# A change to a kernel

A Trainium2 kernel in raw Bass. Each change is traced through the code before it is run; then its result is given, and at the end why.

## The inputs

From the reference program:

~~~python
kernel_name = 'mk_audio_tower_d1_tok_audfeat1024_r4_a0508b'
~~~

The reference program's inputs, by name, type and shape:

~~~text
x: float32 [64, 125, 256]
L0_tok_Wd: float32 [512, 512]
L0_tok_bd: float32 [512]
L0_tok_Wp: float32 [256, 512]
L0_tok_bp: float32 [256]
L0_tok_gamma: float32 [256]
L0_tok_beta: float32 [256]
L0_attn_Wq: float32 [256, 256]
L0_attn_Wk: float32 [256, 256]
L0_attn_Wv: float32 [256, 256]
L0_attn_Wo: float32 [256, 256]
L0_attn_W_down_kv: float32 [256, 64]
L0_attn_W_up_k: float32 [64, 256]
L0_attn_W_up_v: float32 [64, 256]
L0_ffn_W1: float32 [4, 256, 1024]
L0_ffn_b1: float32 [4, 1024]
L0_ffn_W2: float32 [4, 1024, 256]
L0_ffn_b2: float32 [4, 256]
L0_ffn_Wu: float32 [256, 1]
L0_ffn_bu: float32 [1]
~~~

## The kernel

This version passes the check below. Parts that the changes do not touch are left out, as marked.

~~~python
from contextlib import ExitStack
import concourse.bass as bass
from concourse import mybir
F32 = mybir.dt.float32
F32R = mybir.dt.float32r
ALU = mybir.AluOpType
ACT = mybir.ActivationFunctionType
AX = mybir.AxisListType
P = 128
CLIPS, FRAMES, D = 64, 125, 256
S = FRAMES // 2
HALF = 64
TILES = CLIPS // 2
ROWS = 2 * S
F2D = 2 * D
HEADS, DH, LAT = 16, 16, 64
QUADS, HPQ = 4, 4
FF, EXPERTS = 1024, 4
KD, KF, KT = D // P, F2D // P, FF // P
CHUNKS, TPC = 8, TILES // 8
CW = TPC * ROWS
LN_EPS = 1e-5
CLAMP = 10000.0
SCALE_INV = 16.0
LAST_LAG = 4
PEELED = 3
WCOLS = KD * FF
PREP = 2 * WCOLS // CHUNKS
def build(nc, x, Wd, bd, Wp, bp, gamma, beta, Wq, Wk, Wv, Wo, Wdown, Wupk, Wupv,
          W1, b1, W2, b2, Wu, bu, c_ident, c_decay, c_headmask, c_gate, out):
    ctx = ExitStack()
    with ctx:
        def sem(name):
            return ctx.enter_context(nc.semaphore(name))
        def sb(name, shape, dt=F32, stack=None):
            return (stack or ctx).enter_context(nc.sbuf_tensor(name, shape, dt))
        x2_hi = sb("x2_hi", [P, KD, TILES * ROWS], F32R)
        x2_lo = sb("x2_lo", [P, KD, TILES * ROWS], F32R)
# ... lines 39 to 41 left out
        ident = sb("ident_sb", [P, P])
        b12T = sb("b12T", [P, EXPERTS * KT + EXPERTS * KD])
        gate = sb("gate", [P, 2 * EXPERTS])
        logit = sb("logit", [P, TPC])
# ... lines 46 to 54 left out
        psum = ctx.enter_context(nc.psum_tensor("psum", [P, 8, 512], F32))
        scratch = resid[:, :, :].rearrange("p t d -> p (t d)")
        used = [0]
        def stage(cols):
            used[0] += cols
            return scratch[:, used[0] - cols:used[0]]
# ... lines 61 to 78 left out
        wkvd = sb("wkvd", [P, KD, LAT], stack=pa)
# ... lines 80 to 84 left out
        wu_b = sb("wu_b", [P, D], stack=pa)
# ... lines 86 to 89 left out
        xT_hi = sb("xT_hi", [P, KF, P], F32R, pa)
        xT_lo = sb("xT_lo", [P, KF, P], F32R, pa)
        ha_hi = sb("ha_hi", [P, CW], F32R, pa)
        ha_lo = sb("ha_lo", [P, CW], F32R, pa)
        hid = sb("hid", [P, F2D], stack=pa)
        y_stats = sb("y_stats", [P, 6], stack=pa)
        y_mv = sb("y_mv", [P, 2], stack=pa)
        y_ve = sb("y_ve", [P, 1], stack=pa)
        y_rstd = sb("y_rstd", [P, 1], stack=pa)
# ... lines 99 to 107 left out
        xnT = sb("xnT", [P, KD, P], stack=pa)
# ... lines 109 to 120 left out
        xn2 = sb("xn2", [P, D], stack=pa)
        logit_terms = sb("logit_terms", [P, D], stack=pa)
# ... lines 123 to 129 left out
        pb.close()
        bk_f, bk_y, bk_s, bk_h, bk_x, bk_o = (0, 5, 6), 1, 3, 5, 6, 7
        ps_xT = psum[:, bk_x, :].rearrange("p (k c) -> p k c", k=KF)
        ps_x2T = psum[:, bk_x, 0:KD * P]
        ps_xnT = psum[:, bk_x, 0:KD * P]
        ps_q = psum[:, bk_x, 0:KD * P].rearrange("p (m c) -> p m c", m=KD)
        ps_lat = psum[0:LAT, bk_x, KD * P:KD * P + P]
        ps_sc = psum[:, bk_s:bk_s + 2, 0:2 * HPQ * S]
        ps_sc_h = ps_sc.rearrange("p b (h k) -> p b h k", k=S)
        ps_pT = psum[:, bk_s:bk_s + 2, :]
        ps_h = psum[:, bk_h, :]
        ps_y = psum[:, bk_h, 0:D]
        ps_v = psum[:, bk_o, 0:D]
        ps_at = psum[:, bk_o, 0:D]
        ps_oT = psum[:, bk_o, 0:KD * P]
        ps_ye = psum[:, bk_o, 0:D]
        ps_k = psum[:, bk_o, 0:KD * P].rearrange("p (m c) -> p m c", m=KD)
        ps_pv = psum[:, bk_o, :].rearrange("p (h b e d) -> p h b e d", h=HEADS // 2, b=2, e=2)
# ... lines 148 to 153 left out
        x_turned, xT_hi_ok, xT_lo_ok, hid_sum = sem("x_turned"), sem("xT_hi_ok"), sem("xT_lo_ok"), sem("hid_sum")
        hid_ok, hid_turned, hidT_hi_ok, hidT_lo_ok = sem("hid_ok"), sem("hid_turned"), sem("hidT_hi_ok"), sem("hidT_lo_ok")
        y_sum, y_st_ok, y_mv_ok, y_ve_ok, y_rstd_ok = (sem(s) for s in ("y_sum", "y_st_ok", "y_mv_ok", "y_ve_ok", "y_rstd_ok"))
        y_normed, y_scaled, h0_ok = sem("y_normed"), sem("y_scaled"), sem("h0_ok")
        h0_st_ok, h0_mv_ok, h0_ve_ok, h0_rstd_ok = sem("h0_st_ok"), sem("h0_mv_ok"), sem("h0_ve_ok"), sem("h0_rstd_ok")
        xn_ok, xn_turned, xnT_ok, q_sum = sem("xn_ok"), sem("xn_turned"), sem("xnT_ok"), sem("q_sum")
        lat_ok, q_ok, k_sum, k_cp_ok, k_exp_ok = (sem(s) for s in ("lat_ok", "q_ok", "k_sum", "k_cp_ok", "k_exp_ok"))
        v_sum, v_ok = sem("v_sum"), sem("v_ok")
        sc_sum, sc_clipped, sc_decayed, max_ok, sc_shifted = (sem(s) for s in ("sc_sum", "sc_clipped", "sc_decayed", "max_ok", "sc_shifted"))
        probs_ok, sum_ok, inv_ok, p_turned, pT_ok = (sem(s) for s in ("probs_ok", "sum_ok", "inv_ok", "p_turned", "pT_ok"))
        pv_sum, o_ok, o_turned, oT_ok, at_sum = (sem(s) for s in ("pv_sum", "o_ok", "o_turned", "oT_ok", "at_sum"))
        h1_ok, h1_st_ok, h1_mv_ok, h1_ve_ok, h1_rstd_ok = (sem(s) for s in ("h1_ok", "h1_st_ok", "h1_mv_ok", "h1_ve_ok", "h1_rstd_ok"))
        xn2_ok, xn2_turned, x2_hi_ok, x2_lo_ok, logit_ok = (sem(s) for s in ("xn2_ok", "xn2_turned", "x2_hi_ok", "x2_lo_ok", "logit_ok"))
        g_exp, g_step, w_ok = sem("g_exp"), sem("g_step"), sem("w_ok")
        f1_sum, h_ok, h_hi_ok, h_lo_ok, f2_sum = (sem(s) for s in ("f1_sum", "h_ok", "h_hi_ok", "h_lo_ok", "f2_sum"))
        y_pad, ye_ok, ye_turned, acc_ok = sem("y_pad"), sem("ye_ok"), sem("ye_turned"), sem("acc_ok")
        we_hi_ok, we_lo_ok, stored = sem("we_hi_ok"), sem("we_lo_ok"), sem("stored")
        N_SPLIT = KF + KF // 2
        def runs(n, lag):
            return not isinstance(n, int) or 0 <= n - lag < TILES
        def wait(eng, s, n, more=0, each=1):
            if isinstance(n, int):
                count = min(n + more, TILES) * each
                if count > 0:
                    eng.wait_ge(s, count)
            else:
                eng.wait_ge(s, (n + more) * each)
        def tile_rows(t):
            return resid[:, bass.ds(t, 1), :].rearrange("p t d -> p (t d)")
        def steps(eng, step):
            for m in range(PEELED):
                for j in range(TPC):
                    step(m, j, TPC * m + j)
            with eng.Fori(PEELED, CHUNKS) as m:
                for j in range(TPC):
                    step(m, j, m * TPC + j)
            for j in range(LAST_LAG):
                step(CHUNKS, j, TILES + j)
        def ffn_in_window(m):
            return not isinstance(m, int) or m >= 2
        def older(m, age):
            return not isinstance(m, int) or m >= age
        def chunks(eng, chunk):
            chunk(0, CHUNKS - 1)
            for e in range(1, EXPERTS):
                with eng.Fori(0, CHUNKS) as c:
                    chunk(e, c)
        block = ctx.enter_context(nc.Block())
        @block.sync
        def _(sp):
            for t in range(2):
                sp.dma_start(wd_raw[:, 2 * t:2 * t + 2, :], Wd.rearrange("(a p) f -> p a f", p=P)[:, 2 * t:2 * t + 2, :]).then_inc(ld_tok, 16)
            sp.dma_start(ident[:, :], c_ident).then_inc(ld_small, 16)
            sp.dma_start(wp_raw, Wp.rearrange("(a p) f -> p a f", p=P)).then_inc(ld_tok, 16)
            sp.wait_ge(zeroed, 1)
            def load_x(n):
                if not runs(n, 0):
                    return
                wait(sp, x_turned, n)
                for half in range(2):
                    rows = x[bass.ds(2 * n + half, 1), 0:2 * S, :].rearrange("a (t j) d -> (a t) (j d)", j=2)
                    for a, b in ((0, 48), (48, S)):
                        sp.dma_start(x_sb[HALF * half + a:HALF * half + b, :], rows[a:b, :]).then_inc(x_loaded, 16)
            load_x(0)
            for row in (0, 32):
                sp.dma_start(bias_raw[row:row + 1, 0:F2D], bd.rearrange("(a d) -> a d", a=1)).then_inc(ld_bias, 16)
                sp.dma_start(bias_raw[row:row + 1, F2D:], bp.rearrange("(a d) -> a d", a=1)).then_inc(ld_bias, 16)
            for src, dst in ((Wk, wk_raw), (Wv, wv_raw), (Wdown, wdown), (Wq, wq), (Wo, wo)):
                d = dst if len(dst.shape) == 3 else dst.rearrange("p (a b) -> p a b", a=KD)
                sp.dma_start(d[:, :, :], src.rearrange("(a p) f -> p a f", p=P)).then_inc(ld_att, 16)
            sp.dma_start(wup[:, 0:D], Wupk).then_inc(ld_up, 16)
            sp.dma_start(wup[:, D:], Wupv).then_inc(ld_up, 16)
            sp.dma_start(b12_raw[0:EXPERTS * KT, :], b1.rearrange("e (f p) -> (e f) p", p=P)).then_inc(ld_b12, 16)
            sp.dma_start(b12_raw[EXPERTS * KT:EXPERTS * (KT + KD), :], b2.rearrange("e (f p) -> (e f) p", p=P)).then_inc(ld_b12, 16)
            sp.dma_start(gamma_b[:, :], gamma.partition_broadcast(P)).then_inc(ld_small, 16)
            sp.dma_start(beta_b[:, :], beta.partition_broadcast(P)).then_inc(ld_small, 16)
            sp.dma_start(wu_b[:, :], Wu.rearrange("d o -> (d o)").partition_broadcast(P)).then_inc(ld_small, 16)
            sp.dma_start(neg_bu[:, :], bu.partition_broadcast(P)).then_inc(ld_small, 16)
            sp.dma_start(decay[:, :], c_decay).then_inc(ld_small, 16)
            sp.dma_start(headmask[:, :], c_headmask).then_inc(ld_small, 16)
            sp.dma_start(gate[:, :], c_gate).then_inc(ld_small, 16)
            sp.dma_start(we_raw0.rearrange("p (k f) -> p k f", k=KD), W1[0].rearrange("(k p) f -> p k f", p=P)).then_inc(ld_we0, 16)
            def step(m, j, n):
                if isinstance(n, int) and n == 0:
                    return
                load_x(n)
                if isinstance(n, int) and n == 1:
                    sp.wait_ge(we0_lo, 1)
                    sp.dma_start(we_raw0.rearrange("p (k f) -> p k f", k=KT), W2[0].rearrange("(k p) f -> p k f", p=P)).then_inc(ld_we0, 16)
            steps(sp, step)
            sp.wait_ge(y_sum, TILES)
            for e in range(1, EXPERTS):
                if e > 1:
                    sp.wait_ge(we_lo_ok, CHUNKS * (e - 1))
                sp.dma_start(we_raw[:, 0:WCOLS].rearrange("p (k f) -> p k f", k=KD), W1[e].rearrange("(k p) f -> p k f", p=P)).then_inc(ld_we, 16)
                sp.dma_start(we_raw[:, WCOLS:].rearrange("p (k f) -> p k f", k=KT), W2[e].rearrange("(k p) f -> p k f", p=P)).then_inc(ld_we, 16)
            with sp.Fori(0, CHUNKS) as c:
                sp.wait_ge(acc_ok, c * TPC + TPC * ((EXPERTS - 1) * CHUNKS + 1))
                for half in range(2):
                    for j in range(TPC):
                        o = out[bass.ds(2 * TPC * c + (2 * j + half), 1), :, :].rearrange("a t d -> (a t) d")
                        r = resid[:, bass.ds(TPC * c + j, 1), :].rearrange("p t d -> p (t d)")
                        for a, b in ((0, 48), (48, S)):
                            sp.dma_start(o[a:b, :], r[HALF * half + a:HALF * half + b, :]).then_inc(stored, 16)
            sp.wait_ge(stored, 16 * 4 * TILES)
        @block.gpsimd
        def _(pool):
            nc.gpsimd.memset(x_sb[:, :], 0.0).then_inc(zeroed, 1)
            nc.gpsimd.memset(bias2[:, :].bitcast(F32), 0.0).then_inc(zeroed, 1)
            nc.gpsimd.memset(ones[:, :].bitcast(F32), 1.0).then_inc(zeroed, 1)
            nc.gpsimd.memset(neg_half[:, :], -0.5).then_inc(zeroed, 1)
            nc.gpsimd.memset(eps[:, :], LN_EPS).then_inc(zeroed, 1)
            nc.gpsimd.memset(probs[:, :, :], 0.0).then_inc(zeroed, 1)
            nc.gpsimd.memset(q_bd[:, :, :], 0.0).then_inc(zeroed, 1)
            nc.gpsimd.memset(v_bd[:, :, :, :, :], 0.0).then_inc(zeroed, 1)
            nc.gpsimd.memset(y_sb[:, :, :, :], 0.0).then_inc(y_pad, 1)
            pool.wait_ge(ld_small, 8 * 16)
            def rstd(n, mv, mv_ok, ve, ve_ok, r, r_ok):
                wait(pool, mv_ok, n, 1)
                nc.gpsimd.tensor_tensor(ve[:, :], mv[:, 1:2], eps[:, :], ALU.add).then_inc(ve_ok, 1)
                wait(pool, ve_ok, n, 1)
                nc.gpsimd.tensor_tensor(r[:, :], ve[:, :], neg_half[:, :], ALU.pow).then_inc(r_ok, 1)
            def pause():
                nc.gpsimd.tensor_tensor(tick[:, :], eps[:, :], eps[:, :], ALU.add)
            def step(m, j, n):
                if runs(n, 1):
                    h = tile_rows(n - 1)
                    wait(pool, y_normed, n - 1, 1)
                    pause()
                    nc.gpsimd.tensor_tensor(h, h, gamma_b[:, :], ALU.mult).then_inc(y_scaled, 1)
                    wait(pool, y_scaled, n - 1, 1)
                    pause()
                    nc.gpsimd.tensor_tensor(h, h, beta_b[:, :], ALU.add).then_inc(h0_ok, 1)
                if runs(n, 4):
                    rstd(n - 4, h1_mv, h1_mv_ok, h1_ve, h1_ve_ok, h1_rstd, h1_rstd_ok)
                if runs(n, 1):
                    rstd(n - 1, h0_mv, h0_mv_ok, h0_ve, h0_ve_ok, h0_rstd, h0_rstd_ok)
                    wait(pool, k_cp_ok, n - 1, 1)
                    wait(pool, sc_sum, n - 1)
                    nc.gpsimd.tensor_tensor(
                        k_exp[:, :, :, :],
                        k_cp[:, :, :].unsqueeze(2).broadcast_to([P, QUADS, HPQ, S]),
                        headmask[:, :].unsqueeze(1).unsqueeze(3).broadcast_to([P, QUADS, HPQ, S]),
                        ALU.mult).then_inc(k_exp_ok, 1)
                if runs(n, 0):
                    rstd(n, y_mv, y_mv_ok, y_ve, y_ve_ok, y_rstd, y_rstd_ok)
                if isinstance(n, int) and n < 2:
                    part = slice(n * WCOLS, (n + 1) * WCOLS)
                    pool.wait_ge(we0_hi, n + 1)
                    nc.gpsimd.tensor_tensor(we_lo[0][:, part], we_raw0, we_hi[0][:, part].bitcast(F32),
                                            ALU.subtract).then_inc(we0_lo, 1)
            steps(pool, step)
            for e in range(1, EXPERTS):
                with pool.Fori(0, CHUNKS) as c:
                    part = bass.ds(PREP * c, PREP)
                    pool.wait_ge(we_hi_ok, c + (CHUNKS * (e - 1) + 1))
                    nc.gpsimd.tensor_tensor(we_lo[e % 2][:, part], we_raw[:, part],
                                            we_hi[e % 2][:, part].bitcast(F32), ALU.subtract).then_inc(we_lo_ok, 1)
        @block.scalar
        def _(act):
# ... lines 314 to 328 left out
            def hidden(e, g, f, bank, hi, used):
                act.wait_ge(f1_sum, g * KT + (f + 1))
                nc.scalar.activation(psum[:, bank, 0:CW], psum[:, bank, 0:CW], ACT.Relu,
                                     bias=b12T[:, e * KT + f:e * KT + f + 1]).then_inc(h_ok, 1)
                act.wait_ge(h_ok, g * KT + (f + 1))
                if not isinstance(used, int) or used > 0:
                    act.wait_ge(f2_sum, used)
                nc.scalar.activation(hi, psum[:, bank, 0:CW], ACT.Copy).then_inc(h_hi_ok, 1)
            def expert_out(e, g):
                act.wait_ge(f2_sum, g * KT + KT)
                if not isinstance(g, int) or g > 0:
                    act.wait_ge(ye_turned, g * TPC)
                for d in range(KD):
                    col = EXPERTS * KT + e * KD + d
                    nc.scalar.activation(y_sb[:, d, :, 0:S],
                                         psum[:, bk_y + d, 0:CW].rearrange("p (b t) -> p b t", t=S), ACT.Identity,
                                         bias=b12T[:, col:col + 1]).then_inc(ye_ok, 1)
            def gate_exp(c):
                act.wait_ge(logit_ok, c * TPC + TPC)
                nc.scalar.activation(u_exp[:, :], logit[:, :], ACT.Exp, bias=neg_bu[:, 0:1], scale=-1.0).then_inc(g_exp, 1)
            def step(m, j, n):
                if runs(n, 0):
                    wait(act, x_turned, n, 1)
                    wait(act, y_sum, n)
                    nc.scalar.activation(xT_hi[:, :, :], ps_xT, ACT.Copy).then_inc(xT_hi_ok, 1)
                if runs(n, 3):
                    wait(act, p_turned, n - 3, 1)
                    wait(act, pv_sum, n - 3)
                    for b in range(2):
                        last = nc.scalar.activation(pT[:, 4 * b:4 * b + 4, :].rearrange("p h q -> p (h q)"),
                                                    ps_pT[:, b, :], ACT.Copy)
                    last.then_inc(pT_ok, 1)
                if j == 0 and older(m, 2):
                    gate_exp(m - 2)
                if ffn_in_window(m):
                    hidden(0, m - 2, 2 * j, bk_f[0], ha_hi[:, :], (m - 2) * KT + 2 * j)
                if runs(n, 0):
                    wait(act, hid_sum, n, 1)
                    wait(act, hid_turned, n)
                    nc.scalar.activation(hid[:, :], ps_h, ACT.Tanh).then_inc(hid_ok, 1)
                if ffn_in_window(m):
                    hidden(0, m - 2, 2 * j + 1, bk_f[0], ha_hi[:, :], (m - 2) * KT + (2 * j + 1))
                if runs(n, 4):
                    wait(act, xn2_turned, n - 4, 1)
                    nc.scalar.activation(
                        x2_hi[:, :, bass.ds(ROWS * (n - 4), ROWS)].rearrange("p k (b t) -> p k b t", b=2),
                        ps_x2T.rearrange("p (k b t) -> p k b t", k=KD, b=2)[:, :, :, 0:S], ACT.Copy).then_inc(x2_hi_ok, 1)
                if runs(n, 0):
                    wait(act, hid_turned, n, 1)
                    nc.scalar.activation(xT_hi[:, :, :], ps_xT, ACT.Copy).then_inc(hidT_hi_ok, 1)
                if runs(n, 2):
                    wait(act, v_sum, n - 2, 1)
                    wait(act, pv_sum, n - 2)
                    pv = ps_v.rearrange("p (h e d) -> p h e d", h=HEADS // 2, e=2)
                    for clip in range(2):
                        for par in range(2):
                            last = nc.scalar.activation(
                                v_bd[HALF * par:HALF * (par + 1), :, clip, par, :],
                                pv[HALF * clip:HALF * (clip + 1), :, par, :], ACT.Copy)
                    last.then_inc(v_ok, 1)
                    wait(act, sc_shifted, n - 2, 1)
                    nc.scalar.activation(probs[:, :, 0:S], probs[:, :, 0:S], ACT.Exp).then_inc(probs_ok, 1)
                if runs(n, 1):
                    wait(act, xn_turned, n - 1, 1)
                    wait(act, q_sum, n - 1)
                    nc.scalar.activation(xnT[:, :, :].rearrange("p k c -> p (k c)"), ps_xnT, ACT.Copy).then_inc(xnT_ok, 1)
                if runs(n, 3):
                    wait(act, o_turned, n - 3, 1)
                    wait(act, at_sum, n - 3)
                    nc.scalar.activation(oT[:, :, :].rearrange("p k c -> p (k c)"), ps_oT, ACT.Copy).then_inc(oT_ok, 1)
                if j == TPC - 1 and ffn_in_window(m):
                    expert_out(0, m - 2)
                if runs(n, 1):
                    wait(act, q_sum, n - 1, 1)
                    wait(act, v_sum, n - 1)
                    wait(act, k_sum, n - 1)
                    nc.scalar.activation(latT[:, :], ps_lat, ACT.Copy).then_inc(lat_ok, 1)
                    wait(act, sc_sum, n - 1)
                    for odd in range(2):
                        for clip in range(2):
                            last = nc.scalar.activation(
                                q_bd[HALF * clip:HALF * (clip + 1), odd::2, HALF * clip:HALF * (clip + 1)],
                                ps_q[HALF * odd:HALF * (odd + 1), :, HALF * clip:HALF * (clip + 1)], ACT.Copy)
                    last.then_inc(q_ok, 1)
                    wait(act, k_sum, n - 1, 1)
                    wait(act, k_exp_ok, n - 1)
                    for odd in range(2):
                        for clip in range(2):
                            last = nc.scalar.activation(
                                k_cp[HALF * clip:HALF * (clip + 1), odd::2, :],
                                ps_k[HALF * odd:HALF * (odd + 1), :, HALF * clip:HALF * clip + S], ACT.Copy)
                    last.then_inc(k_cp_ok, 1)
                if isinstance(n, int) and n < 2:
                    act.wait_ge(ld_we0, 16 * (n + 1))
                    nc.scalar.activation(we_hi[0][:, n * WCOLS:(n + 1) * WCOLS], we_raw0, ACT.Copy).then_inc(we0_hi, 1)
            steps(act, step)
            gate_exp(CHUNKS - 1)
            act.wait_ge(at_sum, TILES)
            act.wait_ge(xn2_turned, TILES)
            act.wait_ge(g_exp, CHUNKS)
            act.wait_ge(w_ok, CHUNKS)
            def split_next(e, c):
                part = bass.ds(PREP * c, PREP)
                act.wait_ge(ld_we, 32 * (e + 1))
                if e:
                    act.wait_ge(f2_sum, KT * CHUNKS * e)
                nc.scalar.activation(we_hi[(e + 1) % 2][:, part], we_raw[:, part], ACT.Copy).then_inc(we_hi_ok, 1)
            def chunk(e, c):
                g = c + CHUNKS * e
                for f in range(KT):
                    hidden(e, g, f, bk_f[f % 3], h_hi[:, f % 4, :], g * KT + (f - 3) if f >= 4 or e else 0)
                    if e == 0:
                        split_next(0, f)
                expert_out(e, g)
                if 0 < e < EXPERTS - 1:
                    split_next(e, c)
            chunks(act, chunk)
        @block.vector
        def _(dve):
            for k in range(N_SPLIT):
                dve.wait_ge(setup_hi, k + 1)
                if k < KF:
                    dst, hi = wdT_lo[:, k, :], wdT_hi[:, k, :]
                else:
                    two = slice(2 * (k - KF), 2 * (k - KF) + 2)
                    dst = wpT_lo[:, two, :].rearrange("p a d -> p (a d)")
                    hi = wpT_hi[:, two, :].rearrange("p a d -> p (a d)")
                nc.vector.tensor_tensor(dst, psum[:, k, :], hi.bitcast(F32), ALU.subtract).then_inc(setup_lo, 1)
            dve.wait_ge(ld_att, 5 * 16)
            nc.vector.tensor_tensor(wkv[:, :, :].rearrange("p a b -> p (a b)"), wk_raw, wv_raw, ALU.add).then_inc(wkv_sum, 1)
            dve.wait_ge(zeroed, 8)
            dve.wait_ge(ld_bias, 64)
# ... lines 461 to 469 left out
            def hidden_lo(g, f, bank, hi, lo):
                dve.wait_ge(h_hi_ok, g * KT + (f + 1))
                nc.vector.tensor_tensor(lo, psum[:, bank, 0:CW], hi.bitcast(F32), ALU.subtract).then_inc(h_lo_ok, 1)
            def add_tile(src, t, col, count):
                dve.wait_ge(ye_turned, count)
                flat = w_gate[:, :, :].rearrange("p e t -> p (e t)")
                nc.vector.scalar_tensor_tensor(out=tile_rows(t), in0=src, scalar=flat[:, bass.ds(col, 1)], in1=tile_rows(t),
                                               op0=ALU.mult, op1=ALU.add).then_inc(acc_ok, 1)
            def gate_weights(c):
                dve.wait_ge(g_exp, c + 1)
                nc.vector.tensor_scalar(u_den[:, :], u_exp[:, :], 1.0, None, ALU.add).then_inc(g_step, 1)
                dve.wait_ge(g_step, c * 3 + 2)
                nc.vector.reciprocal(u[:, :], u_den[:, :]).then_inc(g_step, 1)
                dve.wait_ge(g_step, c * 3 + 3)
                for e in range(EXPERTS):
                    last = nc.vector.tensor_scalar(w_step[:, e, :], u[:, :], gate[:, e:e + 1],
                                                   gate[:, EXPERTS + e:EXPERTS + e + 1], ALU.is_gt, ALU.mult)
                last.then_inc(g_step, 1)
                dve.wait_ge(g_step, c * 3 + 4)
                nc.vector.tensor_tensor(w_gate[:, :, bass.ds(c * TPC, TPC)], w_step[:, :, :],
                                        u[:, :].unsqueeze(1).broadcast_to([P, EXPERTS, TPC]), ALU.mult).then_inc(w_ok, 1)
            def step(m, j, n):
# ... lines 492 to 527 left out
                if runs(n, 4):
                    wait(dve, h1_rstd_ok, n - 4, 1)
                    wait(dve, xn2_turned, n - 4)
                    nc.vector.tensor_scalar(xn2[:, :], tile_rows(n - 4), h1_mv[:, 0:1], h1_rstd[:, 0:1],
                                            ALU.subtract, ALU.mult).then_inc(xn2_ok, 1)
                if runs(n, 1):
                    nc.vector.bn_aggr(h0_mv[:, :], h0_stats[:, :]).then_inc(h0_mv_ok, 1)
                if runs(n, 2):
# ... lines 536 to 539 left out
                    nc.vector.tensor_tensor(
                        probs[:, :, 0:S].rearrange("p (b h) k -> p b h k", b=2), ps_sc_h,
                        row_max[:, :].rearrange("p (b h) -> p b h", b=2).unsqueeze(3).broadcast_to([P, 2, 2 * HPQ, S]),
                        ALU.subtract).then_inc(sc_shifted, 1)
                if ffn_in_window(m):
                    hidden_lo(m - 2, 2 * j + 1, bk_f[0], ha_hi[:, :], ha_lo[:, :])
                if runs(n, 4):
                    wait(dve, xn2_ok, n - 4, 1)
                    if j == 0 and older(m, 2):
                        dve.wait_ge(g_exp, m - 1)
                    nc.vector.tensor_tensor_reduce(logit_terms[:, :], xn2[:, :], wu_b[:, :], 1.0, 0.0, ALU.mult, ALU.add,
                                                   logit[:, j:j + 1]).then_inc(logit_ok, 1)
                if runs(n, 3):
                    wait(dve, pv_sum, n - 3, 1)
                    wait(dve, inv_ok, n - 3, 1)
                    wait(dve, o_turned, n - 3)
                    for clip in range(2):
                        rows = slice(HALF * clip, HALF * (clip + 1))
# ... lines 558 to 562 left out
                if runs(n, 1):
                    wait(dve, h0_rstd_ok, n - 1, 1)
                    wait(dve, xn_turned, n - 1)
                    nc.vector.tensor_scalar(xn[:, :], tile_rows(n - 1), h0_mv[:, 0:1], h0_rstd[:, 0:1],
                                            ALU.subtract, ALU.mult).then_inc(xn_ok, 1)
                if runs(n, 4):
                    wait(dve, x2_hi_ok, n - 4, 1)
                    cols = bass.ds(ROWS * (n - 4), ROWS)
                    nc.vector.tensor_tensor(
                        x2_lo[:, :, cols].rearrange("p k (b t) -> p k b t", b=2),
                        ps_x2T.rearrange("p (k b t) -> p k b t", k=KD, b=2)[:, :, :, 0:S],
                        x2_hi[:, :, cols].rearrange("p k (b t) -> p k b t", b=2).bitcast(F32),
                        ALU.subtract).then_inc(x2_lo_ok, 1)
                if runs(n, 0):
                    wait(dve, hidT_hi_ok, n, 1)
                    nc.vector.tensor_tensor(xT_lo[:, :, :], ps_xT, xT_hi[:, :, :].bitcast(F32), ALU.subtract).then_inc(hidT_lo_ok, 1)
                if j == 1 and older(m, 2):
                    gate_weights(m - 2)
                if runs(n, 2):
                    wait(dve, probs_ok, n - 2, 1)
                    nc.vector.tensor_reduce(row_sum[:, :], probs[:, :, 0:S], AX.X, ALU.add).then_inc(sum_ok, 1)
                if runs(n, 0):
                    wait(dve, y_sum, n, 1)
                    nc.vector.bn_stats(y_stats[:, :], ps_y).then_inc(y_st_ok, 1)
                    wait(dve, y_st_ok, n, 1)
# ... lines 588 to 590 left out
                if runs(n, 0):
                    nc.vector.bn_aggr(y_mv[:, :], y_stats[:, :]).then_inc(y_mv_ok, 1)
                if runs(n, 3):
                    wait(dve, at_sum, n - 3, 1)
# ... lines 595 to 599 left out
            def add_chunk(e, before, g):
                for j in range(TPC):
                    add_tile(ps_yeT[:, j, :], before * TPC + j, g * TPC + (j - TPC), g * TPC)
            def chunk(e, c):
                g = c + CHUNKS * e
                for f in range(KT):
                    hidden_lo(g, f, bk_f[f % 3], h_hi[:, f % 4, :], h_lo[:, f % 4, :])
                    if f == 2:
                        add_chunk(e, (c + (CHUNKS - 1)) % CHUNKS, g)
# ... lines 609 to 611 left out
        def _(pe):
# ... lines 613 to 643 left out
            def split_product(dst, lhs_hi, lhs_lo, rhs_hi, rhs_lo, first, last):
                nc.tensor.matmul(dst, lhs_hi, rhs_hi, start=first, stop=False)
                nc.tensor.matmul(dst, lhs_hi, rhs_lo, start=False, stop=False)
                return nc.tensor.matmul(dst, lhs_lo, rhs_hi, start=False, stop=last)
            def first_layer(e, g, c, f, bank, free):
                if not isinstance(free, int) or free > 0:
                    pe.wait_ge(h_lo_ok, free)
                w_hi = we_hi[e % 2][:, 0:WCOLS].rearrange("p (k f) -> p k f", k=KD)
                w_lo = we_lo[e % 2][:, 0:WCOLS].rearrange("p (k f) -> p k f", k=KD)
                cols, feats = bass.ds(c * CW, CW), slice(f * P, (f + 1) * P)
                for k in range(KD):
                    last = split_product(psum[:, bank, 0:CW], w_hi[:, k, feats], w_lo[:, k, feats],
                                         x2_hi[:, k, cols], x2_lo[:, k, cols], k == 0, k == KD - 1)
                last.then_inc(f1_sum, 1)
            def second_layer(e, g, f, hi, lo):
                pe.wait_ge(h_lo_ok, g * KT + (f + 1))
                if f == 0 and (not isinstance(g, int) or g > 0):
                    pe.wait_ge(ye_ok, g * KD)
                w_hi = we_hi[e % 2][:, WCOLS:].rearrange("p (k d) -> p k d", k=KT)
                w_lo = we_lo[e % 2][:, WCOLS:].rearrange("p (k d) -> p k d", k=KT)
                for d in range(KD):
                    last = split_product(psum[:, bk_y + d, 0:CW], w_hi[:, f, d * P:(d + 1) * P], w_lo[:, f, d * P:(d + 1) * P],
                                         hi, lo, f == 0, f == KT - 1)
                last.then_inc(f2_sum, 1)
            def turn_tile(j, dst):
                for d in range(KD):
                    last = nc.tensor.transpose(dst[:, d * P:(d + 1) * P],
                                               y_sb[:, d, 2 * j:2 * j + 2, :].rearrange("p b t -> p (b t)"), ident[:, :])
                last.then_inc(ye_turned, 1)
            def step(m, j, n):
# ... lines 674 to 680 left out
                if runs(n, 0):
                    wait(pe, x_loaded, n, 1, 64)
                    wait(pe, q_ok, n - 1)
                    for k in range(KF):
                        last = nc.tensor.transpose(ps_xT[:, k, :], x_sb[:, k * P:(k + 1) * P], ident[:, :])
                    last.then_inc(x_turned, 1)
                if ffn:
                    first_layer(0, g, g, 2 * j, bk_f[0], g * KT + 2 * j)
                if runs(n, 2):
                    wait(pe, q_ok, n - 2, 1)
                    wait(pe, k_exp_ok, n - 2, 1)
                    if runs(n, 3):
                        wait(pe, pT_ok, n - 3, 1)
                    for c in range(QUADS):
                        last = nc.tensor.matmul(ps_sc[:, c // 2, (c % 2) * HPQ * S:(c % 2 + 1) * HPQ * S], q_bd[:, c, :],
                                                k_exp[:, c, :, :].rearrange("p h k -> p (h k)"), start=True, stop=True)
                    last.then_inc(sc_sum, 1)
                if older(m, 3):
                    pe.wait_ge(ye_ok, g * KD)
                    if isinstance(n, int) and n > TILES:
                        pe.wait_ge(h1_ok, n - 3)
                    else:
                        wait(pe, k_cp_ok, n - 2, 1)
                    turn_tile(j, ps_ye)
                if runs(n, 0):
                    wait(pe, xT_lo_ok, n, 1)
                    wait(pe, y_normed, n)
                    nc.tensor.matmul(ps_h, ones[:, :], bias2[:, 0:F2D], start=True, stop=False)
                    for k in range(KF):
                        last = split_product(ps_h, xT_hi[:, k, :], xT_lo[:, k, :], wdT_hi[:, k, :], wdT_lo[:, k, :],
# ... lines 711 to 715 left out
                if runs(n, 3):
                    wait(pe, pT_ok, n - 3, 1)
                    wait(pe, v_ok, n - 3, 1)
                    wait(pe, k_cp_ok, n - 2, 1)
                    if older(m, 3):
                        pe.wait_ge(acc_ok, (m - 3) * TPC + (j + 1))
# ... lines 722 to 725 left out
                if runs(n, 4):
                    wait(pe, xn2_ok, n - 4, 1)
                    if runs(n, 0):
                        wait(pe, xT_lo_ok, n, 1)
                    for k in range(KD):
                        last = nc.tensor.transpose(ps_x2T[:, k * P:(k + 1) * P], xn2[:, k * P:(k + 1) * P], ident[:, :])
                    last.then_inc(xn2_turned, 1)
                if runs(n, 0):
                    wait(pe, hid_ok, n, 1)
                    if runs(n, 4):
                        wait(pe, x2_lo_ok, n - 4, 1)
                    for k in range(KF):
                        last = nc.tensor.transpose(ps_xT[:, k, :], hid[:, k * P:(k + 1) * P], ident[:, :])
                    last.then_inc(hid_turned, 1)
                if runs(n, 2):
                    wait(pe, lat_ok, n - 2, 1)
                    wait(pe, k_cp_ok, n - 2, 1)
                    if runs(n, 3):
                        wait(pe, o_ok, n - 3, 1)
                    nc.tensor.matmul(ps_v, latT[:, :], wup[:, D:], start=True, stop=True).then_inc(v_sum, 1)
                if ffn:
                    second_layer(0, g, 2 * j + 1, ha_hi[:, :], ha_lo[:, :])
                if runs(n, 1):
                    wait(pe, xn_ok, n - 1, 1)
                    if runs(n, 0):
                        wait(pe, hidT_lo_ok, n, 1)
                    elif runs(n, 4):
                        wait(pe, x2_lo_ok, n - 4, 1)
                    for k in range(KD):
                        last = nc.tensor.transpose(ps_xnT[:, k * P:(k + 1) * P], xn[:, k * P:(k + 1) * P], ident[:, :])
                    last.then_inc(xn_turned, 1)
                if runs(n, 3):
                    wait(pe, o_ok, n - 3, 1)
                    if runs(n, 2):
                        wait(pe, v_ok, n - 2, 1)
                    for k in range(KD):
                        last = nc.tensor.transpose(ps_oT[:, k * P:(k + 1) * P],
                                                   o_sb[:, k * P // DH:(k + 1) * P // DH, :].rearrange("p h d -> p (h d)"), ident[:, :])
                    last.then_inc(o_turned, 1)
                if runs(n, 0):
                    wait(pe, hidT_lo_ok, n, 1)
                    nc.tensor.matmul(ps_y, ones[:, :], bias2[:, F2D:], start=True, stop=False)
                    for k in range(KF):
                        last = split_product(ps_y, xT_hi[:, k, :], xT_lo[:, k, :], wpT_hi[:, k, :], wpT_lo[:, k, :],
                                             False, k == KF - 1)
                    last.then_inc(y_sum, 1)
                if runs(n, 3):
                    wait(pe, oT_ok, n - 3, 1)
                    for k in range(KD):
                        last = nc.tensor.matmul(ps_at, oT[:, k, :], wo[:, k, :], start=(k == 0), stop=(k == KD - 1))
                    last.then_inc(at_sum, 1)
                if runs(n, 1):
                    wait(pe, xnT_ok, n - 1, 1)
                    for k in range(KD):
                        nc.tensor.matmul(ps_lat, wkvd[:, k, :], xnT[:, k, :], start=(k == 0), stop=(k == KD - 1))
                    for q in range(KD):
                        for k in range(KD):
                            last = nc.tensor.matmul(ps_q[:, q, :], wq[:, k, q * P:(q + 1) * P], xnT[:, k, :],
                                                    start=(k == 0), stop=(k == KD - 1))
                    last.then_inc(q_sum, 1)
                    wait(pe, lat_ok, n - 1, 1)
                    if runs(n, 3):
                        wait(pe, h1_ok, n - 3, 1)
                    elif runs(n, 2):
                        wait(pe, v_ok, n - 2, 1)
                    for q in range(KD):
                        last = nc.tensor.matmul(ps_k[:, q, :], wup[:, q * P:(q + 1) * P], latT[:, :], start=True, stop=True)
                    last.then_inc(k_sum, 1)
                if isinstance(m, int) and m == 1 and j == TPC - 1:
                    pe.wait_ge(we0_lo, 2)
            steps(pe, step)
            pe.wait_ge(h1_ok, TILES)
            pe.wait_ge(x2_lo_ok, TILES)
            pe.wait_ge(y_normed, TILES)
            def chunk(e, c):
                g = c + CHUNKS * e
                if e:
                    pe.wait_ge(we_lo_ok, CHUNKS * e)
                for f in range(3):
                    first_layer(e, g, c, f, bk_f[f], g * KT)
                turn_chunk(g)
                for f in range(KT):
                    second_layer(e, g, f, h_hi[:, f % 4, :], h_lo[:, f % 4, :])
                    if f + 3 < KT:
                        first_layer(e, g, c, f + 3, bk_f[f % 3], g * KT + (f + 1))
            def turn_chunk(g):
                pe.wait_ge(ye_ok, g * KD)
                pe.wait_ge(acc_ok, g * TPC - TPC)
                for j in range(TPC):
                    turn_tile(j, ps_yeT[:, j, :])
            chunks(pe, chunk)
            turn_chunk(CHUNKS * EXPERTS)
_INS = ['x', 'L0_tok_Wd', 'L0_tok_bd', 'L0_tok_Wp', 'L0_tok_bp', 'L0_tok_gamma', 'L0_tok_beta', 'L0_attn_Wq',
        'L0_attn_Wk', 'L0_attn_Wv', 'L0_attn_Wo', 'L0_attn_W_down_kv', 'L0_attn_W_up_k', 'L0_attn_W_up_v',
        'L0_ffn_W1', 'L0_ffn_b1', 'L0_ffn_W2', 'L0_ffn_b2', 'L0_ffn_Wu', 'L0_ffn_bu']
_OUT = (CLIPS, S, D)
def constants():
    import numpy as np
    row = np.arange(P) % HALF
    decay = np.exp(np.float32(-0.01 * 0.01) * np.abs(row[:, None] - np.arange(S)[None, :]).astype(np.float32))
    headmask = (row[:, None] // DH == np.arange(HPQ)[None, :]).astype(np.float32)
    step = (np.arange(EXPERTS)[None, :] - row[:, None]) % EXPERTS + 1
    gate = np.concatenate([np.where(step == 1, -1.0, (step - 1) / EXPERTS), 1.0 / step], axis=1)
    return {"c_ident": np.eye(P, dtype=np.float32), "c_decay": (decay / np.float32(SCALE_INV)).astype(np.float32),
            "c_headmask": headmask, "c_gate": gate.astype(np.float32)}
def kernel(**inputs):
# ... lines 832 to 838 left out
    for name in _INS + list(tables):
        a = _np.ascontiguousarray(tables[name] if name in tables else inputs[name])
        arrays[f"in_{name}_dram"] = a
        args.append(nc.dram_tensor(f"in_{name}_dram", a.shape, _mybir.dt.from_np(a.dtype), kind="ExternalInput").ap())
    args.append(nc.dram_tensor("out_0_dram", _OUT, F32, kind="ExternalOutput").ap())
# ... lines 844 to 847 left out
~~~

## The check

Each version is built for the chip and then run in the instruction-level simulator with its race detector on. The run must end, and the outputs must be finite and agree with the reference within bounds. A version can fail by a data race, a semaphore race, a deadlock, NaN or inf, wrong values, a read of memory that it has not written, or a refusal by the build. The simulator fills memory that was never written with NaN and refuses most reads of bytes that still belong to an earlier tile.

## Change 1, to the kernel above

~~~diff
--- before.py
+++ after.py
@@ -133,11 +133,12 @@
         ps_x2T = psum[:, bk_x, 0:KD * P]
         ps_xnT = psum[:, bk_x, 0:KD * P]
         ps_q = psum[:, bk_x, 0:KD * P].rearrange("p (m c) -> p m c", m=KD)
-        ps_lat = psum[0:LAT, bk_x, KD * P:KD * P + P]
+        ps_lat = psum[0:LAT, bk_o, 0:P]
         ps_sc = psum[:, bk_s:bk_s + 2, 0:2 * HPQ * S]
         ps_sc_h = ps_sc.rearrange("p b (h k) -> p b h k", k=S)
         ps_pT = psum[:, bk_s:bk_s + 2, :]
         ps_h = psum[:, bk_h, :]
+        ps_hT = psum[:, bk_h, :].rearrange("p (k c) -> p k c", k=KF)
         ps_y = psum[:, bk_h, 0:D]
         ps_v = psum[:, bk_o, 0:D]
         ps_at = psum[:, bk_o, 0:D]
@@ -158,7 +159,7 @@
         h0_st_ok, h0_mv_ok, h0_ve_ok, h0_rstd_ok = sem("h0_st_ok"), sem("h0_mv_ok"), sem("h0_ve_ok"), sem("h0_rstd_ok")
         xn_ok, xn_turned, xnT_ok, q_sum = sem("xn_ok"), sem("xn_turned"), sem("xnT_ok"), sem("q_sum")
         lat_ok, q_ok, k_sum, k_cp_ok, k_exp_ok = (sem(s) for s in ("lat_ok", "q_ok", "k_sum", "k_cp_ok", "k_exp_ok"))
-        v_sum, v_ok = sem("v_sum"), sem("v_ok")
+        v_sum, v_ok, lat_sum = sem("v_sum"), sem("v_ok"), sem("lat_sum")
         sc_sum, sc_clipped, sc_decayed, max_ok, sc_shifted = (sem(s) for s in ("sc_sum", "sc_clipped", "sc_decayed", "max_ok", "sc_shifted"))
         probs_ok, sum_ok, inv_ok, p_turned, pT_ok = (sem(s) for s in ("probs_ok", "sum_ok", "inv_ok", "p_turned", "pT_ok"))
         pv_sum, o_ok, o_turned, oT_ok, at_sum = (sem(s) for s in ("pv_sum", "o_ok", "o_turned", "oT_ok", "at_sum"))
@@ -288,6 +289,9 @@
                     rstd(n - 4, h1_mv, h1_mv_ok, h1_ve, h1_ve_ok, h1_rstd, h1_rstd_ok)
                 if runs(n, 1):
                     rstd(n - 1, h0_mv, h0_mv_ok, h0_ve, h0_ve_ok, h0_rstd, h0_rstd_ok)
+                if runs(n, 0):
+                    rstd(n, y_mv, y_mv_ok, y_ve, y_ve_ok, y_rstd, y_rstd_ok)
+                if runs(n, 1):
                     wait(pool, k_cp_ok, n - 1, 1)
                     wait(pool, sc_sum, n - 1)
                     nc.gpsimd.tensor_tensor(
@@ -295,8 +299,6 @@
                         k_cp[:, :, :].unsqueeze(2).broadcast_to([P, QUADS, HPQ, S]),
                         headmask[:, :].unsqueeze(1).unsqueeze(3).broadcast_to([P, QUADS, HPQ, S]),
                         ALU.mult).then_inc(k_exp_ok, 1)
-                if runs(n, 0):
-                    rstd(n, y_mv, y_mv_ok, y_ve, y_ve_ok, y_rstd, y_rstd_ok)
                 if isinstance(n, int) and n < 2:
                     part = slice(n * WCOLS, (n + 1) * WCOLS)
                     pool.wait_ge(we0_hi, n + 1)
@@ -347,10 +349,6 @@
                 act.wait_ge(logit_ok, c * TPC + TPC)
                 nc.scalar.activation(u_exp[:, :], logit[:, :], ACT.Exp, bias=neg_bu[:, 0:1], scale=-1.0).then_inc(g_exp, 1)
             def step(m, j, n):
-                if runs(n, 0):
-                    wait(act, x_turned, n, 1)
-                    wait(act, y_sum, n)
-                    nc.scalar.activation(xT_hi[:, :, :], ps_xT, ACT.Copy).then_inc(xT_hi_ok, 1)
                 if runs(n, 3):
                     wait(act, p_turned, n - 3, 1)
                     wait(act, pv_sum, n - 3)
@@ -358,6 +356,10 @@
                         last = nc.scalar.activation(pT[:, 4 * b:4 * b + 4, :].rearrange("p h q -> p (h q)"),
                                                     ps_pT[:, b, :], ACT.Copy)
                     last.then_inc(pT_ok, 1)
+                if runs(n, 0):
+                    wait(act, x_turned, n, 1)
+                    wait(act, y_sum, n)
+                    nc.scalar.activation(xT_hi[:, :, :], ps_xT, ACT.Copy).then_inc(xT_hi_ok, 1)
                 if j == 0 and older(m, 2):
                     gate_exp(m - 2)
                 if ffn_in_window(m):
@@ -375,7 +377,7 @@
                         ps_x2T.rearrange("p (k b t) -> p k b t", k=KD, b=2)[:, :, :, 0:S], ACT.Copy).then_inc(x2_hi_ok, 1)
                 if runs(n, 0):
                     wait(act, hid_turned, n, 1)
-                    nc.scalar.activation(xT_hi[:, :, :], ps_xT, ACT.Copy).then_inc(hidT_hi_ok, 1)
+                    nc.scalar.activation(xT_hi[:, :, :], ps_hT, ACT.Copy).then_inc(hidT_hi_ok, 1)
                 if runs(n, 2):
                     wait(act, v_sum, n - 2, 1)
                     wait(act, pv_sum, n - 2)
@@ -399,10 +401,11 @@
                 if j == TPC - 1 and ffn_in_window(m):
                     expert_out(0, m - 2)
                 if runs(n, 1):
-                    wait(act, q_sum, n - 1, 1)
+                    wait(act, lat_sum, n - 1, 1)
                     wait(act, v_sum, n - 1)
                     wait(act, k_sum, n - 1)
                     nc.scalar.activation(latT[:, :], ps_lat, ACT.Copy).then_inc(lat_ok, 1)
+                    wait(act, q_sum, n - 1, 1)
                     wait(act, sc_sum, n - 1)
                     for odd in range(2):
                         for clip in range(2):
@@ -439,9 +442,9 @@
                     hidden(e, g, f, bk_f[f % 3], h_hi[:, f % 4, :], g * KT + (f - 3) if f >= 4 or e else 0)
                     if e == 0:
                         split_next(0, f)
+                    if f == KT - 3 and 0 < e < EXPERTS - 1:
+                        split_next(e, c)
                 expert_out(e, g)
-                if 0 < e < EXPERTS - 1:
-                    split_next(e, c)
             chunks(act, chunk)
         @block.vector
         def _(dve):
@@ -544,11 +547,13 @@
                 if ffn_in_window(m):
                     hidden_lo(m - 2, 2 * j + 1, bk_f[0], ha_hi[:, :], ha_lo[:, :])
                 if runs(n, 4):
-                    wait(dve, xn2_ok, n - 4, 1)
-                    if j == 0 and older(m, 2):
-                        dve.wait_ge(g_exp, m - 1)
-                    nc.vector.tensor_tensor_reduce(logit_terms[:, :], xn2[:, :], wu_b[:, :], 1.0, 0.0, ALU.mult, ALU.add,
-                                                   logit[:, j:j + 1]).then_inc(logit_ok, 1)
+                    wait(dve, x2_hi_ok, n - 4, 1)
+                    cols = bass.ds(ROWS * (n - 4), ROWS)
+                    nc.vector.tensor_tensor(
+                        x2_lo[:, :, cols].rearrange("p k (b t) -> p k b t", b=2),
+                        ps_x2T.rearrange("p (k b t) -> p k b t", k=KD, b=2)[:, :, :, 0:S],
+                        x2_hi[:, :, cols].rearrange("p k (b t) -> p k b t", b=2).bitcast(F32),
+                        ALU.subtract).then_inc(x2_lo_ok, 1)
                 if runs(n, 3):
                     wait(dve, pv_sum, n - 3, 1)
                     wait(dve, inv_ok, n - 3, 1)
@@ -566,16 +571,14 @@
                     nc.vector.tensor_scalar(xn[:, :], tile_rows(n - 1), h0_mv[:, 0:1], h0_rstd[:, 0:1],
                                             ALU.subtract, ALU.mult).then_inc(xn_ok, 1)
                 if runs(n, 4):
-                    wait(dve, x2_hi_ok, n - 4, 1)
-                    cols = bass.ds(ROWS * (n - 4), ROWS)
-                    nc.vector.tensor_tensor(
-                        x2_lo[:, :, cols].rearrange("p k (b t) -> p k b t", b=2),
-                        ps_x2T.rearrange("p (k b t) -> p k b t", k=KD, b=2)[:, :, :, 0:S],
-                        x2_hi[:, :, cols].rearrange("p k (b t) -> p k b t", b=2).bitcast(F32),
-                        ALU.subtract).then_inc(x2_lo_ok, 1)
+                    wait(dve, xn2_ok, n - 4, 1)
+                    if j == 0 and older(m, 2):
+                        dve.wait_ge(g_exp, m - 1)
+                    nc.vector.tensor_tensor_reduce(logit_terms[:, :], xn2[:, :], wu_b[:, :], 1.0, 0.0, ALU.mult, ALU.add,
+                                                   logit[:, j:j + 1]).then_inc(logit_ok, 1)
                 if runs(n, 0):
                     wait(dve, hidT_hi_ok, n, 1)
-                    nc.vector.tensor_tensor(xT_lo[:, :, :], ps_xT, xT_hi[:, :, :].bitcast(F32), ALU.subtract).then_inc(hidT_lo_ok, 1)
+                    nc.vector.tensor_tensor(xT_lo[:, :, :], ps_hT, xT_hi[:, :, :].bitcast(F32), ALU.subtract).then_inc(hidT_lo_ok, 1)
                 if j == 1 and older(m, 2):
                     gate_weights(m - 2)
                 if runs(n, 2):
@@ -686,6 +689,12 @@
                     last.then_inc(x_turned, 1)
                 if ffn:
                     first_layer(0, g, g, 2 * j, bk_f[0], g * KT + 2 * j)
+                if older(m, 3):
+                    pe.wait_ge(ye_ok, g * KD)
+                    wait(pe, k_cp_ok, n - 2, 1)
+                    if isinstance(n, int) and n > TILES + 1:
+                        pe.wait_ge(h1_ok, n - 3)
+                    turn_tile(j, ps_ye)
                 if runs(n, 2):
                     wait(pe, q_ok, n - 2, 1)
                     wait(pe, k_exp_ok, n - 2, 1)
@@ -695,13 +704,6 @@
                         last = nc.tensor.matmul(ps_sc[:, c // 2, (c % 2) * HPQ * S:(c % 2 + 1) * HPQ * S], q_bd[:, c, :],
                                                 k_exp[:, c, :, :].rearrange("p h k -> p (h k)"), start=True, stop=True)
                     last.then_inc(sc_sum, 1)
-                if older(m, 3):
-                    pe.wait_ge(ye_ok, g * KD)
-                    if isinstance(n, int) and n > TILES:
-                        pe.wait_ge(h1_ok, n - 3)
-                    else:
-                        wait(pe, k_cp_ok, n - 2, 1)
-                    turn_tile(j, ps_ye)
                 if runs(n, 0):
                     wait(pe, xT_lo_ok, n, 1)
                     wait(pe, y_normed, n)
@@ -732,10 +734,8 @@
                     last.then_inc(xn2_turned, 1)
                 if runs(n, 0):
                     wait(pe, hid_ok, n, 1)
-                    if runs(n, 4):
-                        wait(pe, x2_lo_ok, n - 4, 1)
                     for k in range(KF):
-                        last = nc.tensor.transpose(ps_xT[:, k, :], hid[:, k * P:(k + 1) * P], ident[:, :])
+                        last = nc.tensor.transpose(ps_hT[:, k, :], hid[:, k * P:(k + 1) * P], ident[:, :])
                     last.then_inc(hid_turned, 1)
                 if runs(n, 2):
                     wait(pe, lat_ok, n - 2, 1)
@@ -747,10 +747,10 @@
                     second_layer(0, g, 2 * j + 1, ha_hi[:, :], ha_lo[:, :])
                 if runs(n, 1):
                     wait(pe, xn_ok, n - 1, 1)
-                    if runs(n, 0):
-                        wait(pe, hidT_lo_ok, n, 1)
-                    elif runs(n, 4):
+                    if runs(n, 4):
                         wait(pe, x2_lo_ok, n - 4, 1)
+                    elif runs(n, 0):
+                        wait(pe, xT_lo_ok, n, 1)
                     for k in range(KD):
                         last = nc.tensor.transpose(ps_xnT[:, k * P:(k + 1) * P], xn[:, k * P:(k + 1) * P], ident[:, :])
                     last.then_inc(xn_turned, 1)
@@ -776,18 +776,20 @@
                     last.then_inc(at_sum, 1)
                 if runs(n, 1):
                     wait(pe, xnT_ok, n - 1, 1)
-                    for k in range(KD):
-                        nc.tensor.matmul(ps_lat, wkvd[:, k, :], xnT[:, k, :], start=(k == 0), stop=(k == KD - 1))
                     for q in range(KD):
                         for k in range(KD):
                             last = nc.tensor.matmul(ps_q[:, q, :], wq[:, k, q * P:(q + 1) * P], xnT[:, k, :],
                                                     start=(k == 0), stop=(k == KD - 1))
+                        if q == 0:
+                            if runs(n, 3):
+                                wait(pe, h1_ok, n - 3, 1)
+                            elif runs(n, 2):
+                                wait(pe, v_ok, n - 2, 1)
+                            for k in range(KD):
+                                lat = nc.tensor.matmul(ps_lat, wkvd[:, k, :], xnT[:, k, :], start=(k == 0), stop=(k == KD - 1))
+                            lat.then_inc(lat_sum, 1)
                     last.then_inc(q_sum, 1)
                     wait(pe, lat_ok, n - 1, 1)
-                    if runs(n, 3):
-                        wait(pe, h1_ok, n - 3, 1)
-                    elif runs(n, 2):
-                        wait(pe, v_ok, n - 2, 1)
                     for q in range(KD):
                         last = nc.tensor.matmul(ps_k[:, q, :], wup[:, q * P:(q + 1) * P], latT[:, :], start=True, stop=True)
                     last.then_inc(k_sum, 1)
~~~

### Trace

1. The hunks in order.
 - `ps_lat` moves from bank 6 (`bk_x`, columns 256-383) to bank 7 (`bk_o`, columns 0-127). New `ps_hT` is all of bank 5 (`bk_h`), shared with `ps_h` and `ps_y`. New semaphore `lat_sum`.
 - Pool: `rstd(n, y_*)` moves ahead of the `k_exp` product.
 - Act: the `xT_hi` copy moves after the `pT` copy; the `hidT` copy reads `ps_hT`; `latT` waits on `lat_sum`, with the `q_sum` wait after it; `split_next` moves into the f loop at f = 5.
 - Dve: `x2_lo` and the logit reduction swap places; `xT_lo` reads `ps_hT`.
 - PE: `turn_tile` moves before the scores; the hid transposes write bank 5 without the `x2_lo_ok` wait; the xn transposes wait on `x2_lo_ok`, else `xT_lo_ok`; the latent matmuls sit between q = 0 and q = 1, with the `h1_ok`/`v_ok` wait ahead of them.

2. Bank 5 in step n. PE writes `ps_h`; act's Tanh reads it and raises `hid_ok`; PE waits `hid_ok` n+1 and transposes into `ps_hT`. Act copies after `hid_turned`, dve subtracts after `hidT_hi_ok`, and PE waits `hidT_lo_ok` n+1 before `ps_y`. The next `ps_h` waits `y_normed` n+1. `hid_turned` still orders the hid buffer. Shapes: KF*P = 512, one full bank, and [P, KF, P] matches. Is `bk_f` bank 5 used in the window? The window uses `bk_f[0]` = 0 only, and the later phase waits `y_normed` TILES. Bank 5 is ordered.

3. Bank 6 in step n. x transposes of tile n come first. `xT_hi` is read by act and `ps_xT` by dve to make `xT_lo`; that first dve subtraction lies in left-out lines, with `xT_lo_ok` as its signal. Then the x2 transposes wait `xT_lo_ok` n+1. Act reads `ps_x2T`, dve subtracts, `x2_lo_ok`. The xn transposes wait `x2_lo_ok` n-3 when n >= 4, else `xT_lo_ok`. At n = 32, 33..35, runs(n,4) holds and n = 32 takes the first branch. Then `ps_xnT` is read after `xn_turned`, and q matmuls wait `xnT_ok`. The next x transposes wait `q_ok` n, which covers the `ps_q` reads. `ps_q` spans columns 0-255.
 Does anything overwrite bank 6 while `x2_lo` reads it? Previously the hid transposes were next and waited `x2_lo_ok`; now xn is next and waits. At n = 33..35 x2 transposes need the previous `ps_q` to be read: n = 33 follows `ps_q` of tile 31, written in step 32. The x2 transposes in step 33 wait only `xn2_ok` 30 in print, but scores in step 33 wait `q_ok` n-2 = 31 → 32. Ordered.

4. Bank 6 between q groups: q = 0 writes columns 0-127 with start, and q = 1 does columns 128-255 with start, sequential groups. The latent is in bank 7, so start there clears bits only of bank 7. What is open in bank 7 then? `ps_at` is closed before. `ps_lat` finishes before `ps_k` starts.

5. Bank 7 order on PE in step n: `ps_ye` (m >= 3), then PV, `ps_v`, `ps_oT`, `ps_at`, `ps_lat`, `ps_k`. `ps_lat` needs `ps_at` of n-3 read: `h1_ok` n-2 is awaited, moved ahead of it. With n = 2, `v_ok` 1 is waited. With n = 1, nothing earlier is in bank 7 in print. `ps_k` needs `ps_lat` read: `lat_ok`. The act order `lat_sum`, copy, `lat_ok` closes this, and latT overwriting is covered by `v_sum` and `k_sum`.
 Does `ps_k` still follow `h1_ok`? Yes, through the earlier PE wait. Next `ps_ye` in step n waits `k_cp_ok` n-1 (tile n-2's count), i.e. `ps_k` of step n-1 read.

6. Tail for `ps_ye`: `wait(pe, k_cp_ok, n - 2, 1)` clips to 32. At n = 32, count 31, and step 31's `ps_k` is tile 30, count 31: correct. At n = 33, count 32: step 32's `ps_k`, tile 31. At n = 34, step 33 ends with `ps_at` of tile 30, as runs(33,1) is false; the `h1_ok` wait for n > 33 is n-3 = 31, tiles 0-30. At n = 35, 32. Old code used `n > TILES`; at n = 33 `h1_ok` 30 was needed for tile 29, written in step 32, but `ps_k` of step 32 already follows `h1_ok` 30. Correct.

7. Is the `acc_ok` read of `ps_ye` before PV still guarding? PV waits `acc_ok` (m-3)*TPC+j+1 in left-partial code. The turn now precedes scores. In between PE does scores (banks 3-4), `ps_h`, `p_turned`. Dve's accumulation lies in left-out lines 492-527; its place relative to other dve waits decides any cycle. Before, dve could not meet `ye_turned` until after the scores, so an earlier signal only helps. But the turn now waits `ye_ok` g*KD before the scores; `ye_ok` for g = m-2 means chunk m-3's output, issued by act at the end of m-1, j = 3. That act work precedes latent work of the same step; it needs `f2_sum` and no scores of step m. PE's `k_cp_ok` n-1 was waited after scores, and scores waited `k_exp_ok` n-1, which implies it. Pool `k_exp`'s own waits are `k_cp_ok` and `sc_sum` n-1 only. No cycle.

8. Pool reorder: `rstd(n, y)` now precedes `k_exp` of tile n-1. It waits `y_mv_ok` n+1, which comes from `y_sum` n+1 and PE progress in step n. `k_exp` n-1 is used in step n+1's scores. PE in step n through `y_sum` needs `hidT_lo_ok`, `xn_ok`, `o_ok`, `v_ok` n-1: none is tile n-1's `k_exp`. But act's `k_cp` waits `k_exp_ok` n-1, i.e. tile n-2's, done in pool step n-1. Dve up to `y_mv` needs `h0_rstd_ok`, given earlier by pool. No cycle.

9. Act reorder: `pT` for n-3 waits `p_turned` n-2, then `xT_hi`. Where does PE raise `p_turned`? In lines 674-680 or 711-715, partly unseen. Scores in step n, before `ps_h`, wait `pT_ok` n-2, and `ps_pT` shares banks 3-4 with scores, so `p_turned` for n-3 must precede the scores, before `xT_lo_ok` is waited in print. At 674-680 it fits. For n >= 32 the scores wait likewise at 33. Could it sit at 711-715? Then scores waiting `pT_ok` n-2 would already hang in the passing kernel. So it is in 674-680.

10. Dve: `x2_lo` now waits `x2_hi_ok` n-3, before `o_sb` and `xn`. Act's `x2_hi` follows hidden(2j+1), whose `f2_sum` use needs hidden_lo(2j), and `hid` Tanh; PE's x2 transposes need `pT_ok`, `v_ok` n-2, `xn2_ok`, `xT_lo_ok`, and `acc_ok` before PV. Hidden_lo(2j+1) precedes `x2_lo` on dve. Does PE's PV before x2 need dve's `o_ok` n-2? `v` waits `o_ok` n-2, after x2 and hid transposes. PE reaches x2 without needing anything later on dve, since `xn2` is earlier. The logit is later: act's `gate_exp(m-2)` at j = 0 waits `logit_ok` (m-2)*4+4 = 4m-4: through step 4m-1, earlier. dve at j = 0 waits `g_exp` m-1, from that same step's `gate_exp`. Fine. Does `xn2` get overwritten before logit reads? Same engine, next step; the next `xn2` write follows dve's own wait on `h1_ok`, raised by its h1 add after the logit, with `xn2_turned` covering PE's read.

11. Latent on act: `lat_sum` wait then `ps_lat` copy; PE's q = 0 precedes and `h1_ok` n-2 comes from dve's `at_sum` work, previously also awaited before `ps_k`. Dve's h1 add waits `at_sum`, needing act's `oT`, earlier. No cycle. `split_next` at f = 5 for e = 1, 2 writes `we_hi[(e+1)%2]`, used by expert e-1; the wait `f2_sum` KT*CHUNKS*e covers its last reads, since PE layers precede. Its `we_hi_ok` count per chunk is unchanged. For e = 1, chunk 0: at f = 5, `hidden` has waited `f2_sum` 64+2, so it is satisfied. Pool's `we_lo` write follows `we_hi_ok` and so the same fact. `ld_we` 32*(e+1) waits sync, which waits `we_lo_ok` 8*(e-1)... for e+1 = 2 it is `we_lo_ok` 8, met in phase e = 0. Fine.

12. Every followed access has a line. The riskiest is `ps_lat` in bank 7 over `ps_at`, closed by the moved `wait(pe, h1_ok, n - 3, 1)`; next is `ps_hT` over `ps_h`, closed by `hid_ok`. The residue is unseen dve lines 492-527. The forecast is a pass.

Verdict before the run: it passes the check (chance of passing: 82 in 100).

### Result

The version passed the check.

## Why change 1 passed

A near version failed with a data race:

~~~text
PsumBankConflict: PSUM bank conflict (core 0): Activation READ(psum) and the earlier PE WRITE(psum) both use PSUM bank 7, partitions 0-31, and nothing orders them: the earlier instruction is PE instruction #2912 and engine Activation is only synchronized with PE instructions through #2896.
Prior Instruction I-5539 :  PE Matmult out=[dt.float32@psum_set+3712:[[4096, 128], [1, 128]]] in=[dt.float32@ident_sb_set:[[128, 128], [1, 128]], dt.float32@y_sb_set+640:[[1024, 128], [1, 128]]] start_tensor_calc=True stop_tensor_calc=True is_transpose=True tile_size=(128, 128) tile_position=(0, 0)  update:S[ye_turned]++1
[cut]
~~~

From that version to this one:

~~~diff
--- before.py
+++ after.py
@@ -692,8 +692,7 @@
                 if older(m, 3):
                     pe.wait_ge(ye_ok, g * KD)
-                    if isinstance(n, int) and n > TILES:
+                    wait(pe, k_cp_ok, n - 2, 1)
+                    if isinstance(n, int) and n > TILES + 1:
                         pe.wait_ge(h1_ok, n - 3)
-                    else:
-                        wait(pe, k_cp_ok, n - 2, 1)
                     turn_tile(j, ps_ye)
                 if runs(n, 2):
~~~

The easiest break is the moved `turn_tile(j, ps_ye)`, which writes PSUM bank 7 ahead of the scores. At n = 33 the bank's last use is step 32's `ps_k` for tile 31, which Activation copies into `k_cp`. In the kernel before the change, the turn came after the scores, whose `wait(pe, k_exp_ok, n - 2, 1)` asks for 32; Pool makes `k_exp` only after `k_cp_ok` 32, so that copy was done. Moving the turn drops this cover.

The near version kept `if isinstance(n, int) and n > TILES:` with the `k_cp_ok` wait under `else`. At n = 33 it waited only for `h1_ok` 30, which says nothing of that copy. The message fits: the PE write at `psum_set+3712` is 7*512+128, and `y_sb_set+640` is d = 1, j = 1, the j of n = 33. The Activation read is cut from the message, but in the printed code only the `ps_k` copy of step 32 fits: for Activation's other reads of bank 7 in that step PE has already waited on `v_ok`, `oT_ok` and `lat_ok`, and the wait that the repair adds is the one that this copy raises.

Here `wait(pe, k_cp_ok, n - 2, 1)` is unconditional and asks for 32 at n = 33 (the clip to 32 acts only from n = 34). `h1_ok` starts at n = 34, covering `ps_at` of tile 30. The deciding rule, ordering of two engines per bank and partition group, comes from the message; the Trainium skill's PSUM page agrees that disjoint columns of one bank and quadrant still collide.

The trace in hindsight. Step 6 decided it: at n = 33 "count 32: step 32's `ps_k`, tile 31", and at n = 34 and 35 `h1_ok` 31 and 32. Step 7 adds that the scores' `k_exp_ok` wait used to imply `k_cp_ok`. Two details are false, though neither changes the verdict. Step 7 puts `p_turned` between the turn and PV, while the scores, which directly follow the turn, wait `pT_ok` n-2, so `p_turned` comes before the turn, in lines 674-680 as step 9 finds. Step 3 says that act reads `xT_hi`, while act reads `ps_xT` and writes `xT_hi`. Step 12 named `ps_lat` as the riskiest access, while the near run shows the turn at the window's tail was the fragile place. Step 9 placed `p_turned` by elimination, and steps 3, 7 and 12 leaned on left-out lines; the pass settles those doubts for the simulator only, the chip being not run.

To carry over. When a PSUM write moves ahead of another instruction group on its engine, list the waits that group supplied and recheck each peeled trip past the last tile, where a conditional wait may no longer cover the bank's last reader.
